# A change to a kernel

A Trainium2 kernel in raw Bass. Each change is traced through the code before it is run; then its result is given, and at the end why.

## The inputs

The reference program's inputs, by name, type and shape:

~~~text
x: float32 [6250, 128]
src: int32 [100000]
dst: int32 [100000]
edge_type_200: int32 [100000]
L0_gnn_W_l: float32 [128, 128]
L0_gnn_b_l: float32 [128]
L0_gnn_W_r: float32 [128, 128]
L0_gnn_b_r: float32 [128]
L0_gnn_att: float32 [4, 32]
L0_gnn_bias: float32 [128]
L0_gnn_gamma: float32 [128]
L0_gnn_beta: float32 [128]
L1_gnn_kernel: float32 [128, 128]
L1_gnn_kernel_attention: float32 [256, 1]
L2_gnn_query_kernel: float32 [128, 128]
L2_gnn_query_bias: float32 [128]
L2_gnn_key_kernel: float32 [128, 128]
L2_gnn_key_bias: float32 [128]
L2_gnn_kernel: float32 [128, 128]
L2_gnn_bias: float32 [128]
L3_gnn_rel_emb: float32 [200, 128]
L3_gnn_Wn: float32 [2, 128, 128]
L3_gnn_Wl: float32 [2, 128, 128]
L3_gnn_Wa: float32 [2, 128, 128]
~~~

## The kernel

This version passes the check below. Parts that the changes do not touch are left out, as marked.

~~~python
from contextlib import ExitStack
import itertools
import numpy as np
import concourse.bass as bass
from concourse import mybir
F32 = mybir.dt.float32
F16 = mybir.dt.float16
BF16 = mybir.dt.bfloat16
I16 = mybir.dt.int16
I32 = mybir.dt.int32
ALU = mybir.AluOpType
ACT = mybir.ActivationFunctionType
AX = mybir.AxisListType
P = 128
N, E, D = 6250, 100000, 128
# ... lines 16 to 18 left out
G = 4
RING = 8
# ... lines 21 to 29 left out
TB = T // 8
NBLK = T // TB
BIG = 1e30
# ... lines 33 to 44 left out
class Kit:
    def __init__(self, nc, stack):
        self.nc, self.stack, self.sems = nc, stack, []
    def sb(self, name, shape, dt=F32):
        return self.stack.enter_context(self.nc.sbuf_tensor(name, shape, dt))
    def ps(self, name, shape, dt=F32):
        size = int(np.prod(shape[1:]))
        bank = 512 if dt == F32 else 1024
        t = self.stack.enter_context(self.nc.psum_tensor(name, [shape[0], -(-size // bank) * bank], dt))
        letters = "abcd"[:len(shape) - 1]
        sizes = {x: n for x, n in zip(letters[1:], shape[2:])}
        return t[:, 0:size].rearrange(f"p ({' '.join(letters)}) -> p {' '.join(letters)}", **sizes)
    def sem(self, name):
        if not self.sems:
            self.stack.callback(self.nc.all_engine_barrier)
            self.stack.callback(self.clear)
        sem = self.stack.enter_context(self.nc.semaphore(name))
        self.sems.append(sem.num)
        return sem
# ... lines 64 to 69 left out
def wait_count(eng, sem, value):
    if value > 0:
        eng.wait_ge(sem, value)
def constants(nc, c):
    with ExitStack() as st:
        kit = Kit(nc, st)
# ... lines 76 to 80 left out
        def _(pool):
# ... lines 82 to 93 left out
        def _(dve):
# ... lines 95 to 100 left out
def sort_edges(nc, c, w, src, dst, etype, lo_rows, sorted_dst, runs, etype_at):
    KEYS = (DST, SRC)
    with ExitStack() as st:
        kit = Kit(nc, st)
# ... lines 105 to 148 left out
        bank = [kit.ps(f"sort_ps{i}", [P, 512]) for i in range(8)]
# ... lines 150 to 167 left out
        (turned_lo, hot, hist_done, prefix_done, sum_done, carry_hi_done, carry_done, base_done,
         pick_done, place_done, lo_ps, lo_done) = (
            [kit.sem(f"sort_{n}{k}") for k in (SRC, DST)] for n in
            ("turned_lo", "hot", "hist_done", "prefix_done", "sum_done", "carry_hi_done", "carry_done",
             "base_done", "pick_done", "place_done", "lo_ps", "lo_done"))
        mult_done, split_done, shaped = kit.sem("sort_mult_done"), kit.sem("sort_split_done"), kit.sem("sort_shaped")
        zeroed = kit.sem("sort_zeroed")
        w_cleared, w_loaded, w_turned, w_copied, w_split, w_pieces_in = (
            kit.sem(f"w_{n}") for n in ("cleared", "loaded", "turned", "copied", "split", "pieces_in"))
        rel_zero = kit.sem("w_rel_zero")
        stepped, steps_in, steps_out, rises_done, above_done = (
            kit.sem(f"sort_{n}") for n in ("stepped", "steps_in", "steps_out", "rises_done", "above_done"))
# ... lines 180 to 220 left out
        def _(sp):
# ... lines 222 to 245 left out
            for table, width in pads:
                sp.dma_start(table[NP:NW, :], zero_rows[:, 0:width]).then_inc(w_loaded, 16)
# ... lines 248 to 266 left out
        def _(pe):
# ... lines 268 to 418 left out
        def _(act):
# ... lines 420 to 426 left out
            for i, k in enumerate(KEYS):
                for s in range(US):
                    n = i * US + s
                    wait_count(act, counted, n - 3)
                    for g in blocks(s)[UD:]:
                        at = col(s, g)
                        ins = act.activation(lo[:, n % 4, g], wide[:, 0:P], ACT.Sign, bias=above[:, k, at:at + 1])
                    ins.then_inc(stepped, 1)
            flags = {DST: ps_out, SRC: halves(0)}
            for k in KEYS:
                act.wait_ge(self_mm, self_no[k] + NT)
                act.activation(flag[:, k, 0:T // 2], flags[k][0], ACT.Copy)
                act.activation(flag[:, k, T // 2:T], flags[k][1], ACT.Copy).then_inc(flagged, 1)
            def lane_hots(k, s):
# ... lines 441 to 443 left out
                act.activation(lo[:, 2 * k + s % 2, 0:n], ps_lo[:, 0:n], ACT.Copy).then_inc(lo_done[k], 1)
            lane_hots(*units[0])
            for u, (k, s) in enumerate(units):
                b = 2 * k + s % 2
                for h in range(2):
# ... lines 449 to 451 left out
                    if h == 0:
                        act.wait_ge(hist_done[k], s + 1)
                        act.activation(prefix[:, b], ps_pre[k], ACT.Copy).then_inc(prefix_done[k], 1)
# ... lines 455 to 458 left out
            act.activation(code_out[:, T // 2:T], ps_out[1], ACT.Copy).then_inc(code_done, 1)
            for f in range(2):
                act.wait_ge(back_ps, f + 1)
                for h in range(2):
                    of = bank[2 * f + h].rearrange("p (b t) -> p b t", b=4)[:, :, 0:TB]
                    to = cols[:, f, h * (T // 2):(h + 1) * (T // 2)].rearrange("p (b t) -> p b t", b=4)
                    ins = act.activation(to, of, ACT.Copy)
                ins.then_inc(back_copied, 1)
        @block.vector
        def _(dve):
# ... lines 469 to 484 left out
            dve.tensor_copy(code[:], code_i[:].bitcast(F16)).then_inc(made, 1)
            dve.wait_ge(made, 8)
            dve.wait_ge(prep, 1 + 5)
            def high_hots(k, s, b, sem):
                n, at = len(blocks(s)), col(s, 0)
                dve.tensor_tensor(hi[:, b, 0:n], replicate(high[:, k, at:at + n], 2, NT),
                                  replicate(wide[:, 0:NT], 1, n), ALU.is_equal).then_inc(sem, 1)
            for i, k in enumerate(KEYS):
                for s in range(US):
                    n = i * US + s
                    wait_count(dve, counted, n - 3)
                    for g in blocks(s)[:UD]:
                        at = col(s, g)
# ... lines 498 to 540 left out
            for k in KEYS:
                for i in range(NT):
# ... lines 543 to 548 left out
                    dve.tensor_single_scalar(slot_at[:, n % 16], wide[:, 0:P], self_at[:, k, 1, i:i + 1],
                                             ALU.is_equal).then_inc(self_oh, 1)
            dve.memset(zero_t, 0.0).then_inc(zeroed, 1)
            dve.wait_ge(zeroed, 1)
            for i, k in enumerate(KEYS):
                slot, real_slot, first = c.slot[k], c.real_slot[k], c.first[k]
                sums, last_slot = c.first_bc[k], c.last_slot[k]
# ... lines 556 to 571 left out
                dve.tensor_tensor_scan(sums[:], tiles, zero_t, 0.0, ALU.add, ALU.add).then_inc(unflagged, 1)
                dve.wait_ge(unflagged, 8 * i + 5)
                dve.tensor_single_scalar(real_slot[:], real_slot[:], -1.0, ALU.add).then_inc(derived, 1)
# ... lines 575 to 582 left out
                dve.tensor_copy(first[:], sums[0:1, :]).then_inc(derived, 1)
                dve.wait_ge(real_ps, i + 1)
                wait_count(dve, run_out, 16 * i)
                for h in range(2):
                    to, of = start[:, 4 * h:4 * h + 4], ps_same[h][0:TB]
                    dve.tensor_scalar(to[:, :, 0, :], of, BIG, BIG, ALU.mult, ALU.subtract)
                    ins = dve.tensor_scalar(to[:, :, 1, 0:P - 1], of[:, :, 1:P], BIG, BIG, ALU.mult, ALU.subtract)
                    ins.then_inc(started, 1)
                dve.memset(start[:, :, 1, P - 1:P], -BIG).then_inc(started, 1)
            def hots(k, s):
# ... lines 593 to 596 left out
                dve.tensor_single_scalar(lo_t[:, b, 0:n].rearrange("p g e -> p (g e)"), low_bc[:, b, 0:n * P],
                                         c.lane[:, 0:1], ALU.is_equal).then_inc(turned_lo[k], 1)
                wait_count(dve, pick_done[k], s - 1)
                high_hots(k, s, b, hot[k])
            def permuted(s, part):
                for g in blocks(s):
# ... lines 603 to 611 left out
                    at = col(s, g)
                    dve.tensor_scalar(code_at[:, n % 16], wide[:, 0:P], split[:, s % 2, 1, g:g + 1],
                                      code[:, at:at + 1], ALU.is_equal, ALU.mult).then_inc(perm_oh, 1)
            def tick(u):
# ... lines 616 to 644 left out
                if late:
                    dve.wait_ge(pick_done[kl], sl + 1)
                    at = 4 * kl + sl % 4
# ... lines 648 to 690 left out
        def _(pool):
# ... lines 692 to 727 left out
def load_step(nc, c, x, slot_rows, tab0):
    with ExitStack() as st:
        kit = Kit(nc, st)
# ... lines 731 to 748 left out
        ps_slot = kit.ps("load_ps_slot", [P, 2, NT])
        ps_last = kit.ps("load_ps_last", [TB, 2, 2, NBLK])
        ps_row = kit.ps("load_ps_row", [TB, G, P])
        x_in = [kit.sem(f"load_x_in{j}") for j in range(BATCHES)]
        (x_zero, turned, xt_done, prod, tab_done, ends, ends_ps, wide_done, wide_in, run_done, slot_ps, placed,
         last_ps, last_done, row_ps, row_done, rows_out, degree, root) = (
            kit.sem(f"load_{n}") for n in
            ("x_zero", "turned", "xt_done", "prod", "tab_done", "ends", "ends_ps", "wide_done", "wide_in", "run_done",
             "slot_ps", "placed", "last_ps", "last_done", "row_ps", "row_done", "rows_out", "degree", "root"))
        bias_ps, bias_done = kit.sem("load_bias_ps"), kit.sem("load_bias_done")
        leaned, lean_done = kit.sem("load_leaned"), kit.sem("load_lean_done")
        stored = [kit.sem(f"load_stored{b}") for b in range(2)]
# ... lines 761 to 763 left out
        def _(sp):
# ... lines 765 to 775 left out
            for j in range(BATCHES):
                sp.wait_ge(tab_done, (j + 1) * CB)
                for table, c0, c1 in ((tab0, 0, D + HEADS), (c.win0, D + HEADS, tw)):
                    sp.dma_start(table[j * CB * P:(j + 1) * CB * P, :].rearrange("(i p) d -> p i d", p=P),
# ... lines 780 to 784 left out
        def _(pe):
# ... lines 786 to 820 left out
            for k in (SRC, DST):
                for b in range(NBLK):
                    of = slice(b * TB, (b + 1) * TB)
# ... lines 824 to 829 left out
        def _(act):
            act.wait_ge(bias_ps, 1)
            act.activation(bias_bc[:, 0:D], po[1][:, 0:D], ACT.Copy).then_inc(bias_done, 1)
            act.activation(bias_bc[:, D + HEADS:], po[1][:, D:2 * D], ACT.Copy).then_inc(bias_done, 1)
            act.wait_ge(degree, 1)
            act.activation(c.inv[:], deg[:], ACT.Sqrt).then_inc(root, 1)
            for j in range(BATCHES):
                for s, n in enumerate((G, CB - G)):
                    act.wait_ge(turned, 2 * j + s + 1)
                    wait_count(act, prod, j * CB - (CB - G) * (1 - s))
                    act.activation(xt[:, s, 0:n], px[s][:, 0:n], ACT.Copy).then_inc(xt_done, 1)
        @block.vector
        def _(dve):
# ... lines 843 to 879 left out
            dve.wait_ge(wide_in, 16)
            dve.tensor_tensor(same[:, :, 0:2 * P - 1], wide[:, :, 1:2 * P], wide[:, :, 0:2 * P - 1], ALU.is_equal)\
               .then_inc(run_done, 1)
            dve.wait_ge(run_done, 1)
            for k in (SRC, DST):
                dve.tensor_tensor_scan(run[:, k, 0:2 * P - 1], same[:, k, 0:2 * P - 1], same[:, k, 0:2 * P - 1], 0.0,
                                       ALU.mult, ALU.add).then_inc(run_done, 1)
            for j in range(1, 4):
                evict(j)
            dve.wait_ge(slot_ps, 1)
            dve.scalar_tensor_tensor(place[:], end_tile[:], float(P), ps_slot, ALU.mult, ALU.add).then_inc(placed, 1)
            dve.wait_ge(placed, 1)
            dve.tensor_copy(c.node_row[:], place[:]).then_inc(placed, 1)
            for j in range(4, BATCHES):
                evict(j)
            dve.wait_ge(last_ps, 1)
            dve.tensor_copy(last_f[:], ps_last[:, 1]).then_inc(last_done, 1)
            dve.tensor_tensor(last_row[:], ps_last[:, 1], replicate(c.row_of[:], 1, 2), ALU.add)\
               .then_inc(last_done, 1)
# ... lines 899 to 907 stand in the diff
            .then_inc(landed[q], 16)
def window_starts(nc, engine, first, k):
    return nc.values_load_multi_w_load_instructions(
        first[0:1, k * G:k * G + G], engines=[engine], min_val=0, max_val=NP - 1,
        skip_runtime_bounds_check_because="a tile's first node is a rank among the NP nodes")[1]
def part_table(c, width):
    return c.parts[0:POS * width].rearrange("(r w) -> r w", w=width)
def part_rows(c, width, k):
    return part_table(c, width)[k * G * P:(k + 1) * G * P, :].rearrange("(g p) w -> p g w", p=P)
def carry_masks(dve, c, key, made):
    for b in range(NBLK):
        dve.tensor_single_scalar(c.carry[:, b, b * TB:], c.first_bc[key][0:TB, b * TB:], c.last_node[:, key, b:b + 1],
                                 ALU.is_equal).then_inc(made, 1)
    for b in range(NBLK):
        own = c.carry[:, b, b * TB:(b + 1) * TB]
        dve.wait_ge(made, b + 1)
        dve.tensor_tensor(own, own, c.before[0:TB, 0:TB], ALU.mult).then_inc(made, 1)
def carry_bounds(dve, c, key, last, same, made):
    first, end_slot = c.first_bc[key][0:8, :], c.last_slot[key][0:8, :]
# ... lines 927 to 929 left out
    dve.tensor_tensor(same[:, 1:T], first[:, 1:T], last[:, 0:T - 1], ALU.is_equal).then_inc(made, 1)
    dve.wait_ge(made, 3)
    dve.scalar_tensor_tensor(last[:], end_slot, 0.0, same[:], ALU.is_equal, ALU.mult).then_inc(made, 1)
# ... lines 933 to 938 left out
OB = 4
HEADS = 4
def attention_pass(nc, c, name, key, heads, dot, table, window_table, runs, slot_rows):
# ... lines 942 to 947 left out
    index, slot, first = c.neighbour[key], c.slot[key], c.first[key]
    engine = mybir.EngineType
    with ExitStack() as st:
        kit = Kit(nc, st)
        rows = kit.sb(f"{name}_rows", [P, RING, G, rw])
        win = kit.sb(f"{name}_win", [P, WB, G, D])
        row = kit.sb(f"{name}_row", [P, RB, G * P], F16)
        run = kit.sb(f"{name}_run", [hg, RB, 2 * P])
        sel_t = kit.sb(f"{name}_sel_t", [P, 2, G, P])
        sel = kit.sb(f"{name}_sel", [P, 3, G, P])
# ... lines 958 to 965 left out
        sums = kit.sb(f"{name}_sums", [P, OB, G, w])
        last = prod[0:8].rearrange("p j g h d -> p (j g h d)")[:, 0:T]
        same = kit.sb(f"{name}_same", [8, T])
        ps_z = [kit.ps(f"{name}_ps_z{i}", [P, G, D]) for i in range(2)]
        ps_s = kit.ps(f"{name}_ps_s", [hg, P])
        ps_p = kit.ps(f"{name}_ps_p", [P, G, heads])
        ps_o = [kit.ps(f"{name}_ps_o{i}", [P, 2, 512]) for i in range(2)]
        (sel_t_done, z_done, flat_done, att_done, prod_done, score_done, score_ps, prefix_done, top_done, diff_done, exp_done,
         weight_ps, weight_done, val_done, sums_ps, sums_done, masks, bounds) = (
            kit.sem(f"{name}_{n}") for n in
            ("sel_t_done", "z_done", "flat_done", "att_done", "prod_done", "score_done", "score_ps", "prefix_done", "top_done",
             "diff_done", "exp_done", "weight_ps", "weight_done", "val_done", "sums_ps", "sums_done", "masks",
             "bounds"))
        landed, landed_before = c.pool_dma, list(c.pool_count)
        win_in = [kit.sem(f"{name}_win_in{i}") for i in range(WB)]
        row_in, run_in = ([kit.sem(f"{name}_{n}{i}") for i in range(RB)] for n in ("row_in", "run_in"))
        stored = [kit.sem(f"{name}_stored{i}") for i in range(OB)]
        block = st.enter_context(nc.Block())
        @block.sync
        def _(sp):
# ... lines 986 to 993 left out
            for i in range(OB):
                sp.wait_ge(stored[i], 16 * (GROUPS // OB))
        @block.gpsimd
        def _(pool):
            for k in range(GROUPS):
                gather_rows(pool, k, table, index, rows, val_done, landed)
        @block.tensor
        def _(pe):
            for k in range(GROUPS + 4):
# ... lines 1003 to 1013 left out
                if k < GROUPS:
                    q, b = k % RING, k % WB
# ... lines 1016 to 1018 left out
                    if not dot:
                        pe.wait_ge(landed[q], landed_before[q] + 16 * G * (k // RING + 1))
                    for g in range(G):
                        mm = pe.matmul(ps_z[k % 2][:, g], sel_t[:, k % 2, g], win[:, b, g], start=True, stop=dot)
                        if not dot:
                            mm = pe.matmul(ps_z[k % 2][:, g], c.ident[:], rows[:, q, g, 0:D], start=False, stop=True)
                    mm.then_inc(z_done, 1)
                if 0 <= k - 4 < GROUPS:
                    j = k - 4
                    pe.wait_ge(val_done, j + 1)
                    wait_count(pe, sums_done, j - 1)
                    for g in range(G):
                        mm = pe.matmul(ps_o[j % 2][:, g // 2, g % 2 * w:(g % 2 + 1) * w], sel[:, j % 3, g],
                                       val[:, j % 2, g], start=True, stop=True)
                    mm.then_inc(sums_ps, 1)
        @block.scalar
        def _(act):
            def fetch_row(k):
                at = slice(k * G * P, (k + 1) * G * P)
                wait_count(act, sel_t_done, k - RB + 1)
                act.dma_start(row[:, k % RB], slot_rows[key:key + 1, at].to_broadcast([P, G * P]))\
# ... lines 1040 to 1042 left out
            for k in range(GROUPS + 5):
                if k + RB - 2 < GROUPS:
                    fetch_row(k + RB - 2)
                if 0 <= k - 5 < GROUPS:
                    j = k - 5
                    act.wait_ge(sums_done, j + 1)
                    act.dma_start(part_rows(c, w, j), sums[:, j % OB]).then_inc(stored[j % OB], 16)
                if 0 <= k - 1 < GROUPS and not dot:
                    j = k - 1
                    act.wait_ge(landed[j % RING], landed_before[j % RING] + 16 * G * (j // RING + 1))
# ... lines 1053 to 1055 left out
                    act.activation(prod[:, j % 2, :, :, width], rows[:, j % RING, :, D:], ACT.Copy)\
                       .then_inc(flat_done, 1)
                if 0 <= k - 3 < GROUPS:
                    j = k - 3
                    act.wait_ge(weight_ps, j + 1)
                    wait_count(act, sums_ps, j - 1)
                    act.activation(val[:, j % 2, :, D:w], ps_p, ACT.Copy).then_inc(weight_done, 1)
                if 0 <= k - 4 < GROUPS:
                    j = k - 4
                    act.wait_ge(sums_ps, j + 1)
                    wait_count(act, stored[j % OB], 16 * (j // OB))
                    act.activation(sums[:, j % OB].rearrange("p (i g) w -> p i (g w)", i=2),
                                   ps_o[j % 2][:, :, 0:2 * w], ACT.Copy).then_inc(sums_done, 1)
# ... lines 1069 to 1074 left out
        def _(dve):
# ... lines 1076 to 1081 left out
            for k in range(-1, GROUPS + 4):
                if k + 1 < GROUPS:
# ... lines 1084 to 1086 left out
                    dve.tensor_single_scalar(sel_t[:, j % 2].rearrange("p g e -> p (g e)"), row[:, j % RB],
                                             c.lane[:, 0:1], ALU.is_equal).then_inc(sel_t_done, 1)
# ... lines 1089 to 1094 left out
                if 0 <= k - 1 < GROUPS:
                    j = k - 1
                    if dot:
                        dve.wait_ge(z_done, j + 1)
                        dve.wait_ge(landed[j % RING], landed_before[j % RING] + 16 * G * (j // RING + 1))
                        dve.tensor_tensor(prod[:, j % 2].rearrange("p g h d -> p g (h d)"), ps_z[j % 2],
                                          rows[:, j % RING, :, 0:D], ALU.mult).then_inc(prod_done, 1)
# ... lines 1102 to 1112 left out
                if 0 <= k - 3 < GROUPS:
                    j = k - 3
                    wait_count(dve, sums_ps, j - 2)
                    for g in range(G):
                        dve.tensor_single_scalar(sel[:, j % 3, g], c.iota16[:, 0:P],
                                                 slot[:, j * G + g:j * G + g + 1], ALU.is_equal)
# ... lines 1119 to 1123 left out
                if 0 <= k - 3 < GROUPS:
                    j = k - 3
                    dve.wait_ge(weight_done, j + 1)
                    dve.tensor_tensor(val[:, j % 2, :, 0:D].rearrange("p g (h d) -> p g h d", h=heads),
                                      rows[:, j % RING, :, v0:v0 + D].rearrange("p g (h d) -> p g h d", h=heads),
# ... lines 1129 to 1140 left out
        c.pool_count = [n + 16 * T // RING for n in landed_before]
def edge_score_pass(nc, c, table, window_table, slot_rows):
    key, name, w = SRC, "l1", D + 4
    index, real_slot, first = c.neighbour[key], c.real_slot[key], c.first[key]
    engine = mybir.EngineType
    with ExitStack() as st:
        kit = Kit(nc, st)
        rows = kit.sb("l1_rows", [P, RING, G, w])
        win = kit.sb("l1_win", [P, WB, G, 4])
        row = kit.sb("l1_row", [P, RB, G * P], F16)
        sel_t = kit.sb("l1_sel_t", [P, 2, G, P])
        sel = kit.sb("l1_sel", [P, 2, G, P])
        e = kit.sb("l1_e", [P, 2, 3, G])
        weight = kit.sb("l1_weight", [P, 2, G])
        sums = kit.sb("l1_sums", [P, OB, G, w])
        ps_x = [kit.ps(f"l1_ps_x{i}", [P, G, 4]) for i in range(2)]
        ps_o = [kit.ps(f"l1_ps_o{i}", [P, 2, 512]) for i in range(2)]
        (sel_t_done, spread_done, add_done, leaky_done, e_done, exp_done, sel_done, sums_ps, sums_done, masks) = (
            kit.sem(f"l1_{n}") for n in
            ("sel_t_done", "spread_done", "add_done", "leaky_done", "e_done", "exp_done", "sel_done", "sums_ps",
             "sums_done", "masks"))
        landed, landed_before = c.pool_dma, list(c.pool_count)
        win_in = [kit.sem(f"l1_win_in{i}") for i in range(WB)]
        row_in = [kit.sem(f"l1_row_in{i}") for i in range(RB)]
        stored = [kit.sem(f"l1_stored{i}") for i in range(OB)]
        block = st.enter_context(nc.Block())
        @block.sync
        def _(sp):
# ... lines 1169 to 1174 left out
            for i in range(OB):
                sp.wait_ge(stored[i], 16 * (GROUPS // OB))
        @block.gpsimd
        def _(pool):
            for k in range(GROUPS):
                gather_rows(pool, k, table, index, rows, sums_ps, landed)
        @block.tensor
        def _(pe):
            for k in range(GROUPS + 3):
# ... lines 1184 to 1191 left out
                if 0 <= k - 3 < GROUPS:
                    j = k - 3
                    pe.wait_ge(sel_done, j + 1)
                    wait_count(pe, sums_done, j - 1)
                    for g in range(G):
                        mm = pe.matmul(ps_o[j % 2][:, g // 2, g % 2 * w:(g % 2 + 1) * w], sel[:, j % 2, g],
                                       rows[:, j % RING, g], start=True, stop=True)
                    mm.then_inc(sums_ps, 1)
        @block.scalar
        def _(act):
            def fetch_row(k):
                at = slice(k * G * P, (k + 1) * G * P)
                wait_count(act, sel_t_done, k - RB + 1)
                act.dma_start(row[:, k % RB], slot_rows[key:key + 1, at].to_broadcast([P, G * P]))\
# ... lines 1206 to 1208 left out
            for k in range(GROUPS + 4):
                if k + RB - 2 < GROUPS:
                    fetch_row(k + RB - 2)
                if 0 <= k - 4 < GROUPS:
                    j = k - 4
                    act.wait_ge(sums_done, j + 1)
                    act.dma_start(part_rows(c, w, j), sums[:, j % OB]).then_inc(stored[j % OB], 16)
                if 0 <= k - 3 < GROUPS:
                    j = k - 3
                    act.wait_ge(sums_ps, j + 1)
                    wait_count(act, stored[j % OB], 16 * (j // OB))
                    act.activation(sums[:, j % OB].rearrange("p (i g) w -> p i (g w)", i=2),
                                   ps_o[j % 2][:, :, 0:2 * w], ACT.Copy).then_inc(sums_done, 1)
                if 0 <= k - 1 < GROUPS:
                    j = k - 1
                    act.wait_ge(e_done, j + 1)
                    wait_count(act, sel_done, j - 1)
                    act.activation(weight[:, j % 2], e[:, j % 2, 2], ACT.Exp).then_inc(exp_done, 1)
        @block.vector
        def _(dve):
            carry_masks(dve, c, key, masks)
            for k in range(-1, GROUPS + 2):
                if k + 1 < GROUPS:
# ... lines 1232 to 1234 left out
                    dve.tensor_single_scalar(sel_t[:, j % 2].rearrange("p g e -> p (g e)"), row[:, j % RB],
                                             c.lane[:, 0:1], ALU.is_equal).then_inc(sel_t_done, 1)
                if 0 <= k - 1 < GROUPS:
                    j = k - 1
                    dve.wait_ge(spread_done, j + 1)
                    dve.wait_ge(landed[j % RING], landed_before[j % RING] + 16 * G * (j // RING + 1))
                    dve.tensor_tensor(e[:, j % 2, 0], ps_x[j % 2][:, :, 0], rows[:, j % RING, :, D], ALU.add)\
                       .then_inc(add_done, 1)
                def selections(j, g):
                    at = j * G + g
                    return dve.tensor_scalar(sel[:, j % 2, g], c.iota16[:, 0:P], real_slot[:, at:at + 1],
                                             weight[:, j % 2, g:g + 1], ALU.is_equal, ALU.mult)
                if 0 <= k - 2 < GROUPS:
                    j = k - 2
                    dve.wait_ge(exp_done, j + 1)
                    wait_count(dve, sums_ps, j - 1)
                    selections(j, 0)
                    selections(j, 1)
                if 0 <= k - 1 < GROUPS:
                    j = k - 1
                    dve.wait_ge(add_done, j + 1)
                    dve.scalar_tensor_tensor(e[:, j % 2, 1], e[:, j % 2, 0], LEAK, e[:, j % 2, 0], ALU.mult, ALU.max)\
                       .then_inc(leaky_done, 1)
                if 0 <= k - 2 < GROUPS:
                    selections(k - 2, 2)
                    selections(k - 2, 3).then_inc(sel_done, 1)
                if 0 <= k - 1 < GROUPS:
                    j = k - 1
                    dve.wait_ge(leaky_done, j + 1)
                    wait_count(dve, exp_done, j - 1)
                    dve.tensor_scalar(e[:, j % 2, 2], e[:, j % 2, 1], -2.0, 2.0, ALU.max, ALU.min).then_inc(e_done, 1)
        c.pool_count = [n + 16 * T // RING for n in landed_before]
def sum_pass(nc, c, name, table, types=None):
# ... lines 1268 to 1283 stand in the diff
        stored = [kit.sem(f"{name}_stored{i}") for i in range(OB)]
        block = st.enter_context(nc.Block())
# ... lines 1286 to 1319 stand in the diff
                carry_masks(dve, c, key, masks)
                for b in range(NBLK):
# ... lines 1322 to 1335 stand in the diff
def node_step(nc, c, stage, key, w, weight=None, bias=None, relu=(), outputs=(), out=None):
    heads = {"gat": 4, "dot": 8}.get(stage, 0)
    layer = 1 if stage == "rel1" else 0
    rel = stage in ("rel0", "rel1")
    norm = stage != "rel0"
    own = stage in ("dot", "rel0")
    tw = 0 if weight is None else D if own else D + 5 if stage == "gat" else weight.shape[-1]
    part = part_table(c, w)
    with ExitStack() as st:
        kit = Kit(nc, st)
        name = f"n_{stage}"
        hw = D if rel else w
        FB = 2 if stage == "rel0" else 3
        size = (CB,) * BATCHES if stage == "rel0" else (8, 8, 8, 7, 7, 6, 5)
        begin = [0, *itertools.accumulate(size)]
        cb = max(size)
        last_at = kit.sb(f"{name}_last", [P, NBLK, w])
        last_in = last_at[0:TB]
        head = kit.sb(f"{name}_head", [TB, NBLK, hw])
        fin = kit.sb(f"{name}_fin", [P, FB, cb, w])
# ... lines 1356 to 1359 left out
        else:
            a = kit.sb(f"{name}_a", [P, 2, cb, D])
            xt = kit.sb(f"{name}_xt", [P, 2, G, P]) if weight is not None else None
        b_at = kit.sb(f"{name}_b", [P, 1 if stage == "rel0" else 2, cb, D]) if stage in ("gat", "rel0", "rel1") else None
        b = [b_at[:, 0], b_at[:, 0 if stage == "rel0" else 1]] if b_at is not None else None
# ... lines 1365 to 1369 left out
        if weight is not None:
# ... lines 1371 to 1382 left out
        bank_a = [kit.ps(f"{name}_pa{i}", [P, 512]) for i in range(4)]
        bank_b = kit.ps(f"{name}_pb", [P, 4, 512])
# ... lines 1385 to 1389 left out
        ps_count = bank_a[3].bitcast(F16).rearrange("p (g t n) -> p g t n", g=G, t=2)
        n_po = 3 if stage == "rel0" else 4
        po = bank_a[0:n_po]
        (head_in, patched, patch_out, carry_ps, tops_ps, tops_done, edge, bound, gap_done, exp_done_t, factor_ps,
         factor_done, scaled, types_ps, types_done) = (
            kit.sem(f"{name}_{n}") for n in
            ("head_in", "patched", "patch_out", "carry_ps", "tops_ps", "tops_done", "edge", "bound", "gap_done",
             "tail_exp", "factor_ps", "factor_done", "scaled", "types_ps", "types_done"))
        (den_done, inv_done, ratio_done, shift_done, scaled_x, gamma_done, affine_done, below_done, exp_done,
         elu_done, sum_done, x_done, rrelu_done) = (
            kit.sem(f"{name}_{n}") for n in
            ("den_done", "inv_done", "ratio_done", "shift_done", "scaled_x", "gamma_done", "affine_done",
             "below_done", "exp_done", "elu_done", "sum_done", "x_done", "rrelu_done"))
        stats_done, moments_done, std_done, rstd_done = ([kit.sem(f"{name}_{n}{u}") for u in range(2)] for n in
                                                         ("stats_done", "moments_done", "std_done", "rstd_done"))
        (turned, xt_done, prod, tab_done, self_done, counts_ps, counts_done, agg_ps, agg_added, agg_done) = (
            kit.sem(f"{name}_{n}") for n in
            ("turned", "xt_done", "prod", "tab_done", "self_done", "counts_ps", "counts_done", "agg_ps", "agg_added",
             "agg_done"))
        stored = [kit.sem(f"{name}_stored{i}") for i in range(2)]
        filled = kit.sem(f"{name}_filled")
        landed, before = c.pool_dma, list(c.pool_count)
# ... lines 1412 to 1422 left out
        def _(pool):
            for i in range(NBLK):
                pool.indirect_dma_start(last_in[:, i], None, part,
                                        bass.IndirectOffsetOnAxis(ap=c.last_row[:, key, i:i + 1], axis=0))\
                    .then_inc(landed[i], 16)
            pool.wait_ge(patch_out, 16)
            for j in range(BATCHES):
                wait_count(pool, read_done, (j - FB + 1) * per_batch)
                if stage == "rel0":
                    wait_count(pool, counts_ps, 2 * (j - FB + 1))
                for i in range(size[j]):
                    n = begin[j] + i
                    pool.indirect_dma_start(fin[:, j % FB, i], None, part,
                                            bass.IndirectOffsetOnAxis(ap=c.node_row[:, key, n:n + 1], axis=0))\
                        .then_inc(landed[j], 16)
        @block.sync
        def _(sp):
# ... lines 1440 to 1443 left out
            for j in range(BATCHES):
                rows = slice(begin[j] * P, begin[j + 1] * P)
                if weight is not None:
                    sp.wait_ge(tab_done, begin[j + 1])
                    for table, c0, c1 in outputs:
                        sp.dma_start(table[rows, :].rearrange("(i p) d -> p i d", p=P), tab[:, j % 2, 0:size[j], c0:c1])\
# ... lines 1450 to 1457 left out
            if weight is not None:
# ... lines 1459 to 1463 left out
        def _(pe):
# ... lines 1465 to 1475 left out
            else:
                for i in range(NBLK):
                    pe.wait_ge(landed[i], before[i] + 16)
            if stage == "rel0":
                counts = last_in.bitcast(F16)
                for t in range(2):
                    for h, (c0, c1) in enumerate(((0, 512), (512, T))):
                        for i in range(NBLK):
                            at = max(c0, i * TB)
# ... lines 1485 to 1503 left out
            def by_type(j):
                pe.wait_ge(landed[j], fin_before[j] + 16 * size[j])
                for s, (i0, i1) in pieces(j):
                    m = 2 * j + s
                    wait_count(pe, counts_done, m)
# ... lines 1509 to 1513 left out
                    mm.then_inc(counts_ps, 1)
                    pe.wait_ge(counts_done, m + 1)
# ... lines 1516 to 1522 left out
            def products(j):
# ... lines 1524 to 1530 left out
                for s, (i0, i1) in pieces(j):
                    pe.wait_ge(xt_done, 2 * j + s + 1)
                    for i in range(i0, i1):
# ... lines 1534 to 1538 left out
                        pe.matmul(to, xt[:, s, i - i0], weight, start=bias is None, stop=True).then_inc(prod, 1)
# ... lines 1540 to 1545 left out
        def _(act):
            if heads:
                for g in range(2):
                    act.wait_ge(tops_ps, 1)
                    act.activation(tops[:, :, :, g], bank_a[g][0:heads, 0:2 * GROUPS].rearrange("h (k e) -> h e k", e=2),
                                   ACT.Copy).then_inc(tops_done, 1)
# ... lines 1552 to 1554 left out
                act.activation(factor[:], ps_f, ACT.Copy).then_inc(factor_done, 1)
# ... lines 1556 to 1561 left out
            def by_type(j):
                for s, (i0, i1) in pieces(j):
                    m = 2 * j + s
                    act.wait_ge(counts_ps, m + 1)
                    wait_count(act, agg_ps, begin[j] + i0)
                    act.activation(count_t[:, 0:i1 - i0], ps_count[:, 0:i1 - i0], ACT.Copy).then_inc(counts_done, 1)
                    for i in range(i0, i1):
                        n = begin[j] + i
                        act.wait_ge(agg_added, n + 1)
                        act.activation(c.rel1[:, n], ps_agg[n % 2][:, D:2 * D], ACT.Copy).then_inc(agg_done, 1)
            def products(j):
                for s, (i0, i1) in pieces(j):
                    act.wait_ge(turned, 2 * j + s + 1)
                    wait_count(act, prod, begin[j] - (size[j - 1] - G) * (1 - s) if j else 0)
                    act.activation(xt[:, s, 0:i1 - i0], px[s][:, 0:i1 - i0], ACT.Copy).then_inc(xt_done, 1)
# ... lines 1577 to 1579 left out
                for i in range(size[j]):
# ... lines 1581 to 1590 left out
                    else:
                        at = 0
                        for c0, c1 in (*relu, (weight.shape[-1],) * 2):
                            if c0 > at:
                                ins = act.activation(tab[:, j % 2, i, at:c0], of[:, at:c0], ACT.Copy)
                            if c1 > c0:
                                ins = act.activation(tab[:, j % 2, i, c0:c1], of[:, c0:c1], ACT.Relu)
                            at = c1
                        ins.then_inc(tab_done, 1)
# ... lines 1600 to 1603 left out
            def center(j):
                act.wait_ge(shift_done, j + 1)
                for i in range(size[j]):
                    ins = act.activation(b[j % 2][:, i], a[:, j % 2, i], ACT.Identity, bias=shift[:, j % 2, i:i + 1],
                                         scale=std[:, 0, j % 2, i:i + 1])
                ins.then_inc(scaled_x, 1)
# ... lines 1610 to 1640 left out
        def _(dve):
            if stage == "gat":
                dve.memset(tab[:], 1.0).then_inc(filled, 1)
            if heads:
# ... lines 1645 to 1667 left out
                for i in range(NBLK):
                    dve.wait_ge(landed[i], before[i] + 16)
                dve.wait_ge(head_in, 16)
                dve.wait_ge(factor_done, 1)
                for i, rows in enumerate((last_in, head)):
# ... lines 1673 to 1675 left out
                    dve.tensor_tensor(rows[:, :, D:w], rows[:, :, D:w], factor[:, i], ALU.mult).then_inc(scaled, 1)
# ... lines 1677 to 1683 left out
            def arrived(j):
                dve.wait_ge(landed[j], fin_before[j] + 16 * size[j])
                return fin[:, j % FB, 0:size[j]]
            def statistics(j, u):
# ... lines 1688 to 1690 left out
                for i in range(size[j]):
                    ins = dve.bn_aggr(moments[:, u, j % 2, i], stats[:, u, i])
                ins.then_inc(moments_done[u], 1)
# ... lines 1694 to 1697 left out
            def normalise(j):
                inverse(j, 1)
                for i in range(size[j]):
                    n = begin[j] + i
                    to = c.own[:, n] if stage == "rel1" else c.x[:, n]
                    ins = dve.tensor_scalar(to, a[:, j % 2, i], moments[:, 1, j % 2, i, 0:1], std[:, 1, j % 2, i:i + 1],
                                            ALU.subtract, ALU.mult)
                ins.then_inc(x_done, 1)
# ... lines 1706 to 1717 left out
            def first_half(j):
# ... lines 1719 to 1723 left out
                elif stage == "edge":
                    inverse_den(j, of[:, :, D + 2:D + 3], 1e-9)
                    for i in range(size[j]):
                        ins = dve.scalar_tensor_tensor(a[:, j % 2, i], of[:, i, 0:D], den[:, j % 2, i],
                                                       c.x[:, begin[j] + i], ALU.mult, ALU.add)
                    ins.then_inc(sum_done, 1)
# ... lines 1730 to 1756 left out
            def scaled_sum(j, to):
                for i in range(size[j]):
                    n = begin[j] + i
                    ins = dve.scalar_tensor_tensor(to[:, i], to[:, i], c.inv[:, n:n + 1], c.own[:, n],
                                                   ALU.mult, ALU.add)
                ins.then_inc(sum_done, 1)
# ... lines 1763 to 1822 left out
def build(nc, x, src, dst, etype, weights, out):
# ... lines 1824 to 1834 left out
    with ExitStack() as st:
        kit = Kit(nc, st)
        c.pool_dma = [kit.sem(f"pool_dma{i}") for i in range(RING)]
        c.pool_count = [0] * RING
        c.ident, c.ones, c.before = kit.sb("ident", [P, P]), kit.sb("ones", [P, P]), kit.sb("before", [P, P])
        c.ident16, c.one16 = kit.sb("ident16", [P, P], F16), kit.sb("one16", [1, P], F16)
        c.one_row, c.eps = kit.sb("one_row", [1, P]), kit.sb("eps", [P, 1])
        c.iota16, c.row_of = kit.sb("iota16", [P, 2 * P], F16), kit.sb("row_of", [TB, NBLK])
# ... lines 1843 to 1852 left out
        c.slot, c.real_slot, c.first_bc = ([t[:, i] for t in (by_src, by_dst)] for i in range(3))
# ... lines 1854 to 1899 left out
~~~

## The check

Each version is built for the chip and then run in the instruction-level simulator with its race detector on. The run must end, and the outputs must be finite and agree with the reference within bounds. A version can fail by a data race, a semaphore race, a deadlock, NaN or inf, wrong values, a read of memory that it has not written, or a refusal by the build. The simulator fills memory that was never written with NaN and refuses most reads of bytes that still belong to an earlier tile.

## Change 1, to the kernel above

~~~diff
--- before.py
+++ after.py
@@ -899,9 +899,9 @@
             dve.wait_ge(last_done, 2)
             dve.tensor_tensor(c.last_node[:], ps_last[:, 0], last_f[:], ALU.add).then_inc(last_done, 1)
             dve.tensor_copy(c.last_row[:], last_row[:]).then_inc(last_done, 1)
-def gather_rows(pool, k, table, index, rows, used, landed):
+def gather_rows(pool, k, table, index, rows, used, landed, per=1):
     q = k % RING
-    wait_count(pool, used, k - RING + 1)
+    wait_count(pool, used, per * (k - RING + 1))
     for g in range(G):
         pool.indirect_dma_start(rows[:, q, g, :], None, table,
                                 bass.IndirectOffsetOnAxis(ap=index[:, k * G + g:k * G + g + 1], axis=0))\
@@ -1268,16 +1268,19 @@
     key = DST
     w = D if types is None else 2 * D
     index, real_slot = c.neighbour[key], c.real_slot[key]
+    B = 8 if types is None else 4
     with ExitStack() as st:
         kit = Kit(nc, st)
         rows = kit.sb(f"{name}_rows", [P, RING, G, D])
-        sel = kit.sb(f"{name}_sel", [P, 2, G, P])
+        sel = kit.sb(f"{name}_sel", [P, B, G, P])
         sums = kit.sb(f"{name}_sums", [P, OB, G, w])
-        ps_o = [kit.ps(f"{name}_ps_o{i}", [P, G, D]) for i in range(2)]
+        U = 2 * B if types is None else 5
+        per = 2 if types is not None else 1
+        ps_o = [kit.ps(f"{name}_ps_o{i}", [P, G, D]) for i in range(B if types is None else 3)]
         if types is not None:
-            sel16 = kit.sb(f"{name}_sel16", [P, 2, G, P], F16)
-            kind = kit.sb(f"{name}_kind", [P, 2, G, 2 * P], F16)
-            ps_c = [kit.ps(f"{name}_ps_c{i}", [P, G, 2 * P]) for i in range(2)]
+            sel16 = kit.sb(f"{name}_sel16", [P, B, G, P], F16)
+            kind = kit.sb(f"{name}_kind", [P, B, G, 2 * P], F16)
+            ps_c = [kit.ps(f"{name}_ps_c{i}", [P, 2, 2 * P]) for i in range(U)]
         sel_done, sums_ps, sums_done, masks = (kit.sem(f"{name}_{n}") for n in
                                                ("sel_done", "sums_ps", "sums_done", "masks"))
         landed, landed_before = c.pool_dma, list(c.pool_count)
@@ -1286,34 +1289,49 @@
         @block.sync
         def _(sp):
             for j in range(GROUPS):
-                sp.wait_ge(sums_done, j + 1)
+                sp.wait_ge(sums_done, per * (j + 1))
                 sp.dma_start(part_rows(c, w, j), sums[:, j % OB]).then_inc(stored[j % OB], 16)
             for i in range(OB):
                 sp.wait_ge(stored[i], 16 * (GROUPS // OB))
         @block.gpsimd
         def _(pool):
             for k in range(GROUPS):
-                gather_rows(pool, k, table, index, rows, sums_ps, landed)
+                gather_rows(pool, k, table, index, rows, sums_ps, landed, per)
         @block.tensor
         def _(pe):
             for k in range(GROUPS):
                 pe.wait_ge(sel_done, k + 1)
-                wait_count(pe, sums_done, k - 1)
-                if types is not None:
+                if types is None:
+                    wait_count(pe, sums_done, k - B + 1)
+                    pe.wait_ge(landed[k % RING], landed_before[k % RING] + 16 * G * (k // RING + 1))
                     for g in range(G):
-                        pe.matmul(ps_c[k % 2][:, g], sel16[:, k % 2, g], kind[:, k % 2, g], start=True, stop=True)
-                pe.wait_ge(landed[k % RING], landed_before[k % RING] + 16 * G * (k // RING + 1))
-                for g in range(G):
-                    mm = pe.matmul(ps_o[k % 2][:, g], sel[:, k % 2, g], rows[:, k % RING, g], start=True, stop=True)
-                mm.then_inc(sums_ps, 1)
+                        mm = pe.matmul(ps_o[k % B][:, g], sel[:, k % B, g], rows[:, k % RING, g], start=True, stop=True)
+                    mm.then_inc(sums_ps, 1)
+                    continue
+                for h in range(2):
+                    u = 2 * k + h
+                    wait_count(pe, sums_done, u - U + 1)
+                    for i in range(2):
+                        pe.matmul(ps_c[u % U][:, i], sel16[:, k % B, 2 * h + i], kind[:, k % B, 2 * h + i],
+                                  start=True, stop=True)
+                    pe.wait_ge(landed[k % RING], landed_before[k % RING] + 16 * G * (k // RING + 1))
+                    for i in range(2):
+                        mm = pe.matmul(ps_o[u // 2 % 3][:, 2 * h + i], sel[:, k % B, 2 * h + i], rows[:, k % RING, 2 * h + i],
+                                       start=True, stop=True)
+                    mm.then_inc(sums_ps, 1)
         @block.scalar
         def _(act):
             for k in range(GROUPS):
-                act.wait_ge(sums_ps, k + 1)
                 wait_count(act, stored[k % OB], 16 * (k // OB))
-                if types is not None:
-                    act.activation(sums[:, k % OB].bitcast(F16)[:, :, 2 * D:4 * D], ps_c[k % 2], ACT.Copy)
-                act.activation(sums[:, k % OB, :, 0:D], ps_o[k % 2], ACT.Copy).then_inc(sums_done, 1)
+                if types is None:
+                    act.wait_ge(sums_ps, k + 1)
+                    act.activation(sums[:, k % OB, :, 0:D], ps_o[k % B], ACT.Copy).then_inc(sums_done, 1)
+                    continue
+                for h in range(2):
+                    u, two = 2 * k + h, slice(2 * h, 2 * h + 2)
+                    act.wait_ge(sums_ps, u + 1)
+                    act.activation(sums[:, k % OB, two].bitcast(F16)[:, :, 2 * D:4 * D], ps_c[u % U], ACT.Copy)
+                    act.activation(sums[:, k % OB, two, 0:D], ps_o[u // 2 % 3][:, two], ACT.Copy).then_inc(sums_done, 1)
         @block.vector
         def _(dve):
             if types is not None:
@@ -1322,14 +1340,14 @@
                     dve.wait_ge(masks, NBLK + b + 1)
                     dve.tensor_copy(c.carry16[:, b, b * TB:], c.carry[:, b, b * TB:])
             for k in range(GROUPS):
-                wait_count(dve, sums_ps, k - 1)
+                wait_count(dve, sums_ps, per * (k - B + 1))
                 for g in range(G):
                     at = k * G + g
                     if types is not None:
-                        dve.tensor_single_scalar(kind[:, k % 2, g], c.iota16[:], types[:, at:at + 1], ALU.is_equal)
-                        dve.tensor_single_scalar(sel16[:, k % 2, g], c.iota16[:, 0:P], real_slot[:, at:at + 1],
+                        dve.tensor_single_scalar(kind[:, k % B, g], c.iota16[:], types[:, at:at + 1], ALU.is_equal)
+                        dve.tensor_single_scalar(sel16[:, k % B, g], c.iota16[:, 0:P], real_slot[:, at:at + 1],
                                                  ALU.is_equal)
-                    ins = dve.tensor_single_scalar(sel[:, k % 2, g], c.iota16[:, 0:P], real_slot[:, at:at + 1],
+                    ins = dve.tensor_single_scalar(sel[:, k % B, g], c.iota16[:, 0:P], real_slot[:, at:at + 1],
                                                    ALU.is_equal)
                 ins.then_inc(sel_done, 1)
         c.pool_count = [n + 16 * T // RING for n in landed_before]
~~~

### Trace

1. Hunks in order.
- `gather_rows` gets `per=1` and waits `per * (k - RING + 1)` on `used`.
- In `sum_pass`, `B` is 8 untyped or 4 typed. `sel`, `sel16` and `kind` get B slots.
- `ps_o` becomes 8 tiles untyped or 3 typed. `ps_c` becomes 5 tiles of `[P, 2, 2 * P]`, with `U` = 5 and `per` = 2.
- SP waits `per * (j + 1)` on `sums_done`, and Pool passes `per`.
- PE: the untyped branch uses `k % B`. The typed branch splits a group into units `u = 2k + h`, each with one `sums_ps` increment.
- ACT: the same split, with one `sums_done` per unit.
- DVE: waits `per * (k - B + 1)` and writes slot `k % B`.

2. PSUM space. `kit.ps` rounds to 512 fp32, one bank. Untyped `ps_o` is 4 × 128 = 512 columns, one bank each, 8 banks. Typed: 3 `ps_o` banks, and `ps_c` at 2 × 256 = 512 columns, 5 banks, total 8. The sort also allocates 8 banks in its own scope, so nothing persistent holds PSUM there. All 8 fit.

3. SBUF. Untyped `sel` goes from 4 to 16 KiB. Typed goes from 4+2+4 to 8+4+8 KiB, growth 10 KiB. The total hangs on persistent buffers in left-out lines and cannot be formed. Typed local buffers are rows 16, sums 16, selections 20, about 52 KiB. `attention_pass` has many ring buffers of its own in the same kind of scope, with several sizes unseen. No overflow is shown.

4. Could `kind`/`sel` slots be overwritten early? Typed k=4 writes slot 0, used by group 0, units 0 and 1. DVE waits `sums_ps` ≥ 2·1 = 2, after both units. At k=5 it waits 4, covering group 1. Untyped k=8 waits 1, group 0's sole increment. The last matmul of a unit carries the increment, and the Trainium skill's TensorE page says matmuls complete in program order, so the earlier `ps_c` matmuls are done too. Reuse is ordered.

5. Rows ring: typed k=8 waits `sums_ps` ≥ 2, both halves of group 0; k=9 waits 4. Other callers keep `per=1`. The landed counts are unchanged: k=0 needs 64 above the start, k=8 needs 128. The typed PE waits on them in each half; the second is already met. Pool never runs more than the ring ahead, so the same semaphore for group k+8 cannot be counted before group k is consumed.

6. `ps_c` reuse: unit 5 writes tile 0, last used by unit 0. `u - U + 1` = 1, so unit 0's ACT copy is complete. The `sums_done` increment sits on the second copy, and the `ps_c` copy precedes it on the same ACT queue, which is strict FIFO. Unit 6 waits 2 for tile 1. Ordered.

7. `ps_o` reuse across groups: group 3, unit 6, writes bank 0, last used by units 0 and 1. Unit 6 waits `sums_done` ≥ 2, and both are read. Group 4, unit 8, waits 4, with group 1 being units 2 and 3. A general group k waits 2k−4, and units through 2k−5 are done, which is group k−3 exactly. This closes with no margin.

8. Within one group, what orders the two halves? Take k=0. PE unit 0 writes `ps_o[0][:, 0:2]` (columns 0 to 255 of the bank) and brings `sums_ps` to 1. ACT wakes at `act.wait_ge(sums_ps, u + 1)` = 1, reads `ps_c[0]`, then reads `ps_o[0][:, 0:2]`. Meanwhile PE goes to u=1: `wait_count(pe, sums_done, -3)` emits nothing, and landed is already met. It writes `ps_c[1]`, then `ps_o[u // 2 % 3]` = `ps_o[0][:, 2:4]`, columns 256 to 511 of the same 2 KiB bank, all 128 partitions. ACT may be reading columns 0 to 255 at that time.
In the middle, k=10: unit 20 signals `sums_ps` = 21 and unit 21 waits only `sums_done` ≥ 17. ACT's read of unit 20 raises 21. Nothing orders PE's write of unit 21 with ACT's read of unit 20, both in `ps_o[1]`.
The last group has the same shape.

9. Do disjoint columns save it? The Trainium skill's PSUM page says TensorE writing while ScalarE reads one bank and quadrant raises a collision even at disjoint columns, and both accesses span all four quadrants. The previous code waited for the whole group's `sums_ps` before ACT touched the bank, so this overlap is new.
The timing is close too: ACT first copies 512 `ps_c` elements, and PE first does two 256-column matmuls before the fp32 ones, so the ACT read of `ps_o` can start while the unit's fp32 matmuls run. No semaphore excludes it.

10. Does `start=True` of unit 2k+1 harm the data of unit 2k? It clears written bits over the bank, not data, and no group there accumulates. Values in columns 0 to 255 stay, so bits alone give no wrong sum. A stricter written-bits check on the later read would only add to the same unordered pair.

11. Output side: ACT waits `stored[k % OB]` at 16·(k//4) before both halves. SP waits 2(j+1), after both halves. Bitcast slice `sums[:, k % OB, two].bitcast(F16)` gives `[P, 2, 4D]`; columns 2D to 4D are 256 fp16, matching `ps_c` `[P, 2, 256]`. fp32 columns 0 to D are fp16 columns 0 to 2D, so the copies are disjoint. Operands are legal.

12. Deadlock: PE unit u needs `sums_done` u−4, always from earlier units. ACT needs `sums_ps` u+1. DVE k needs group k−4. No cycle. In the untyped branch every group takes its own bank and ACT waits on it whole, so no bank is shared.

13. Weighing: ring counts, shapes and PSUM size hold. The remaining fault is the half-bank split of `ps_o`, where PE's second half and ACT's read of the first half touch one bank unordered, in every typed group. The forecast is a data race by PSUM bank conflict, met at the first typed groups. The doubt is whether the checker counts disjoint columns of one bank.

Verdict before the run: it fails with a data race (chance of passing: 22 in 100).

### Result

The version failed with a data race.

~~~text
PsumBankConflict: PSUM bank conflict (core 0): Activation READ(l3a_ps_o0) and the earlier PE WRITE(l3a_ps_o0) both use PSUM bank 0, partitions 0-31, and nothing orders them: the earlier instruction is PE instruction #21964 and engine Activation is only synchronized with PE instructions through #21960.
Prior Instruction I-101587 :  PE Matmult out=[dt.float32@l3a_ps_o0_set+384:[[512, 128], [1, 128]]] in=[dt.float32@l3a_rows_set+384:[[4096, 128], [1, 128]], dt.float32@l3a_sel_set+384:[[2048, 128], [1, 128]]] start_tensor_calc=True stop_tensor_calc=True tile_size=(128, 128) tile_position=(0, 0)  update:S[l3a_sums_ps]++1
Current Instruction I-104280 : ACT Activation out=[dt.float32@l3a_sums_set:[[4096, 128], [256, 2], [1, 128]]] in=[dt.float32@l3a_ps_o0_set:[[512, 128], [1, 256]], 0, 1, 0] func=ActivationFunctionType.Copy  update:S[l3a_sums_done]++1
~~~

## Trying a fix

Step 8 found it: Activation's READ of `l3a_ps_o0`, columns 0 to 255, is ordered only through PE #21960, while PE #21964 writes +384, the second half. A repair must put both halves' writes before that read; waiting there keeps the 3 and 5 banks and early `ps_c` copies.

~~~diff
--- before.py
+++ after.py
@@ -1332,4 +1332,5 @@
                     act.wait_ge(sums_ps, u + 1)
                     act.activation(sums[:, k % OB, two].bitcast(F16)[:, :, 2 * D:4 * D], ps_c[u % U], ACT.Copy)
+                    act.wait_ge(sums_ps, 2 * k + 2)
                     act.activation(sums[:, k % OB, two, 0:D], ps_o[u // 2 % 3][:, two], ACT.Copy).then_inc(sums_done, 1)
         @block.vector
~~~

Count 2k+2 covers both units of group k, so ACT reads `ps_o` after all four writes. Group k+3 starts at `sums_done` 2k+2, after both reads. PE unit 2k+1 needs only `sums_done` 2k-3, from groups up to k-2, so the new wait closes no cycle. Each `ps_c` bank serves one unit at a time. A later fault in left-out lines is the remaining risk, and it weighs little. Chance of passing: 90 in 100.

The patched version passed the check.

The run confirms that the added wait removes the reported conflict and that no other fault shows in the check; the patched version was not run on a chip. The patch cures the fault. It gives up the copy of a group's first `ps_o` half before its second half is written, and since `sums_done` sits on that copy, the release of the even unit's `ps_c` bank comes later too. So the sentence that a repair must put both halves' writes before the read is too strict: a PE wait for the read of the first half, placed before the second half's `ps_o` matmuls, would also order the pair. That form was not run.

## Why change 1 failed

The deciding rule, in the message and on the Trainium skill's PSUM page, goes by bank and quadrant, so disjoint columns do not help. Before the change `sums_ps` rose once per group, at its last matmul, and PE came back to the tile only after `wait_count(pe, sums_done, k - 1)`.

A chip could be harmed too (not run): that page gives `PSUM_COLLISION` and wrong read data when such accesses overlap in time.

The trace in hindsight. Step 8 decided it, and step 9 supplied the bank and quadrant rule. The result settles the doubt in step 13, whether the checker counts disjoint columns: it does. Step 12 goes too far where it says that no bank is shared in the untyped branch: groups k and k + 8 use one bank in turn, ordered by `wait_count(pe, sums_done, k - B + 1)`. The recount agrees for 8 banks, 52 KiB of local buffers, unit 6 waiting for 2, unit 8 for 4 and unit 21 for 17. Step 3 rested on left-out lines for the SBUF total and left it open; the patched version keeps the same buffer shapes, so space is no fault in the simulator check.

To carry over. When a change splits one semaphore increment per PSUM tile into one per half, check whether both halves lie in one bank and quadrant. If they do, the reader's wait must cover the last matmul into that bank, or the second half's matmuls must wait for the read of the first half, whatever columns are touched.
